# A change to a kernel

A Trainium2 kernel in Tile for eight cores. Each change is traced through the code before it is run; then its result is given, and at the end why.

## The inputs

From the reference program:

~~~python
kernel_name = 'mk_vit_tower_postln_d1_tok_img512_r4_aa7d07'
~~~

The reference program's inputs, by name, type and shape, before any split over the cores:

~~~text
x: bfloat16 [8, 32, 32, 29]
L0_tok_W: bfloat16 [29, 128]
L0_attn_Wl: bfloat16 [16, 128, 128]
L0_attn_bl: bfloat16 [16, 128]
L0_attn_Wq: bfloat16 [16, 128, 32]
L0_attn_Wk: bfloat16 [16, 128, 32]
L0_attn_Wv: bfloat16 [16, 128, 32]
L0_attn_Wo: bfloat16 [128, 512]
L0_attn_bo: bfloat16 [128]
L0_ffn_Wq: bfloat16 [128, 1024]
L0_ffn_bq: bfloat16 [1024]
L0_ffn_keys: bfloat16 [8, 2, 64, 64]
L0_ffn_w_down: bfloat16 [4096, 128]
L0_ffn_w_up: bfloat16 [4096, 128]
~~~

## The kernel

This version passes the check below.

~~~python
import heapq
import itertools
import math
import numpy as np
import concourse.bass as bass
from concourse import mybir
from concourse.masks import make_identity
from concourse.kernels.custom_comms.mesh import tile_mesh_allgather_device
BF = mybir.dt.bfloat16
F16 = mybir.dt.float16
F32 = mybir.dt.float32
AL = mybir.AluOpType
ACTF = mybir.ActivationFunctionType
AX = mybir.AxisListType
NB = 8
SHIFT = 25.0
def input_shard_spec():
    return {"x": (("core_a", "core_b", "hbm"), None, None, None)}
def _pe_table():
    pos = np.arange(2048, dtype=np.float32)[:, None]
    div = np.exp(np.arange(0, 128, 2, dtype=np.float32) * (-math.log(10000.0) / 128))
    pe = np.zeros((2048, 128), np.float32)
    pe[:, 0::2] = np.sin(pos * div)
    pe[:, 1::2] = np.cos(pos * div)
    return np.ascontiguousarray(pe[:1024])
def kernel(tc, ins, outs):
    nc = tc.nc
    out = outs[0]
    pe_d = nc.inline_tensor(_pe_table(), name="pe_table")
    with tc.tile_pool(name="const", bufs=1) as cp, \
         tc.tile_pool(name="attn", bufs=2) as ap, \
         tc.tile_pool(name="psS", bufs=2, space=bass.MemoryType.PSUM) as psS, \
         tc.tile_pool(name="psO", bufs=1, space=bass.MemoryType.PSUM) as psO:
      fin = cp.tile([128, NB, 128], BF, name="fin")
      KT = cp.tile([128, 4, 1024], F16, name="KT")
      V = cp.tile([128, NB, 16, 33], F16, name="V")
      Qbd = [cp.tile([128, 4, 4, 128], F16, name=f"Qbd{i}") for i in range(2)]
      rall = cp.tile([128, NB, 16], F32, name="rall")
      cand = [cp.tile([128, 8, 4, 8], F32, name=f"cand{i}") for i in range(2)]
      wdT = cp.tile([128, 32, 128], BF, name="wdT")
      BTbd = cp.tile([128, 4, 32, 64], BF, name="BTbd")
      PS = {}
      def mps(name):
          pool, tag = PS["pool"]
          return pool.tile([128, 512], F32, name=name, tag=tag)
      with tc.tile_pool(name="pro", bufs=1) as pro, \
           tc.tile_pool(name="psP", bufs=5, space=bass.MemoryType.PSUM) as psP:
        PS["pool"] = (psP, "p")
        x_sb = pro.tile([128, NB, 29], BF, name="x_sb")
        nc.sync.dma_start(out=x_sb[:], in_=ins["x"].rearrange("b h w f -> (b h w) f").rearrange("(k p) f -> p k f", p=128))
        W_sb = pro.tile([29, 128], BF, name="W_sb")
        nc.scalar.dma_start(out=W_sb[:], in_=ins["L0_tok_W"][:, :])
        pe_sb = pro.tile([128, NB, 128], F32, name="pe_sb")
        pe_r = pe_d[:, :].rearrange("(k p) d -> p k d", p=128)
        nc.scalar.dma_start(out=pe_sb[:, 0:2], in_=pe_r[:, 0:2])
        Wl_sb = pro.tile([128, 16, 128], BF, name="Wl_sb")
        wqkv_sb = pro.tile([128, 16, 3, 32], BF, name="wqkv_sb")
        Wl_r = ins["L0_attn_Wl"].rearrange("h o i -> o h i")
        nc.sync.dma_start(out=Wl_sb[:, 0:8, :], in_=Wl_r[:, 0:8, :])
        for i, nm in enumerate(("Wq", "Wk", "Wv")):
            (nc.scalar, nc.sync, nc.scalar)[i].dma_start(out=wqkv_sb[:, :, i, :], in_=ins["L0_attn_" + nm].rearrange("h i d -> i h d"))
        nc.sync.dma_start(out=Wl_sb[:, 8:16, :], in_=Wl_r[:, 8:16, :])
        bl_sb = pro.tile([16, 128], BF, name="bl_sb")
        nc.sync.dma_start(out=bl_sb[:], in_=ins["L0_attn_bl"][:, :])
        nc.scalar.dma_start(out=pe_sb[:, 2:8], in_=pe_r[:, 2:8])
        Wo_sb = pro.tile([128, 512], BF, name="Wo_sb")
        nc.sync.dma_start(out=Wo_sb[:], in_=ins["L0_attn_Wo"][:, :])
        bo_sb = pro.tile([1, 128], BF, name="bo_sb")
        nc.sync.dma_start(out=bo_sb[:], in_=ins["L0_attn_bo"].rearrange("(o m) -> o m", o=1))
        Wq2_sb = pro.tile([128, 1024], BF, name="Wq2_sb")
        nc.sync.dma_start(out=Wq2_sb[:], in_=ins["L0_ffn_Wq"][:, :])
        bq_sb = pro.tile([8, 128], BF, name="bq_sb")
        nc.sync.dma_start(out=bq_sb[:], in_=ins["L0_ffn_bq"].rearrange("(h x) -> h x", h=8))
        keys_sb = pro.tile([64, 8, 2, 64], BF, name="keys_sb")
        nc.sync.dma_start(out=keys_sb[:], in_=ins["L0_ffn_keys"].rearrange("h p n c -> n h p c"))
        wd_sb = pro.tile([128, 32, 128], BF, name="wd_sb")
        wu_sb = cp.tile([128, 32, 128], BF, name="wu_sb")
        for nm, t in (("w_down", wd_sb), ("w_up", wu_sb)):
            v = ins["L0_ffn_" + nm].rearrange("(i jh j) d -> jh i j d", i=64, jh=2)
            for jh in range(2):
                nc.sync.dma_start(out=t[64 * jh:64 * jh + 64, :, :], in_=v[jh])
        idb = cp.tile([128, 128], BF, name="idb")
        make_identity(nc, idb[:])
        idh = cp.tile([128, 128], F16, name="idh")
        nc.vector.tensor_copy(out=idh[:], in_=idb[:])
        ones = cp.tile([1, 128], F16, name="ones")
        nc.vector.memset(ones[:], 1.0)
        cmask = cp.tile([128, 4, 128], F16, name="cmask")
        nc.gpsimd.memset(cmask[:], 0.0)
        nc.gpsimd.affine_select(out=cmask[:], in_=cmask[:], pattern=[[0, 4], [1, 128]], compare_op=AL.is_ge, fill=-60000.0, base=0, channel_multiplier=-1)
        epsb = cp.tile([128, 1], F32, name="epsb")
        nc.vector.memset(epsb[:], 1e-5)
        nshift = cp.tile([128, 1], F32, name="nshift")
        nc.vector.memset(nshift[:], -SHIFT)
        nc.scalar.preload_act_table_set("natural_log_exp_and_others")
        for q in Qbd:
            nc.gpsimd.memset(q[:].rearrange("p a b c -> p (a b c)").bitcast(F32), 0.0)
        nc.gpsimd.memset(V[:, :, :, 32:33], 1.0)
        for c in cand:
            nc.gpsimd.memset(c[:], -3.0e38)
        xT = pro.tile([29, NB, 128], BF, name="xT")
        pxt = mps("pxt")
        pxtv = pxt[:].bitcast(BF).rearrange("p (k t) -> p k t", k=NB)
        for k in range(NB):
            nc.tensor.transpose(pxtv[0:29, k, :], x_sb[:, k, :], idb[:])
        nc.vector.tensor_copy(out=xT[:], in_=pxtv[0:29])
        h0 = cp.tile([128, NB, 128], F32, name="h0")
        h0h = pro.tile([128, NB, 128], F16, name="h0h")
        h0T = cp.tile([128, NB, 128], F16, name="h0T")
        pht = mps("pht")
        phtv = pht[:].bitcast(F16).rearrange("p (k t) -> p k t", k=NB)
        def embed(a, b):
            n = b - a
            pe_ps = mps("pemb")
            pv = pe_ps[:, 0:128 * n].rearrange("p (k d) -> p k d", k=n)
            for k in range(n):
                nc.tensor.matmul(pv[:, k, :], lhsT=xT[:, a + k, :], rhs=W_sb[:], start=True, stop=True)
            nc.vector.tensor_tensor(out=h0[:, a:b, :], in0=pv, in1=pe_sb[:, a:b, :], op=AL.add)
            nc.scalar.copy(out=h0h[:, a:b, :], in_=h0[:, a:b, :])
            for k in range(a, b):
                nc.tensor.transpose(phtv[:, k, :], h0h[:, k, :], idh[:])
            nc.vector.tensor_copy(out=h0T[:, a:b], in_=phtv[:, a:b])
        embed(0, 2)
        blT = pro.tile([128, 16], BF, name="blT")
        pbl = mps("pbl")
        nc.tensor.transpose(pbl[:, 0:8].bitcast(BF), bl_sb[:], idb[0:16, 0:16])
        nc.vector.tensor_copy(out=blT[:], in_=pbl[:, 0:8].bitcast(BF))
        M_sb = cp.tile([128, 3, 16, 32], F16, name="M_sb")
        for h0_ in range(0, 16, 5):
            n = min(5, 16 - h0_)
            pf = mps("pfold")
            for k in range(n):
                h = h0_ + k
                nc.tensor.matmul(pf[:, 96 * k:96 * k + 96], lhsT=Wl_sb[:, h, :], rhs=wqkv_sb[:, h].rearrange("p a b -> p (a b)"), start=True, stop=True)
            (nc.scalar.copy if h0_ % 2 else nc.vector.tensor_copy)(out=M_sb[:, :, h0_:h0_ + n, :].rearrange("p a h d -> p h a d"),
                           in_=pf[:, 0:96 * n].rearrange("p (h a d) -> p h a d", h=n, a=3))
        bcol = cp.tile([128, 2, 4], F16, name="bcol")
        pb = mps("pbcol")
        for a, w in ((0, 0), (1, 2)):
            for h in range(16):
                r = 32 * (h % 4)
                nc.tensor.matmul(pb[r:r + 32, 4 * a + h // 4:4 * a + h // 4 + 1], lhsT=wqkv_sb[:, h, w, :], rhs=blT[:, h:h + 1], start=True, stop=True, tile_position=(0, r))
        nc.vector.tensor_copy(out=bcol[:].rearrange("p a g -> p (a g)"), in_=pb[:, 0:8])
        Mf = M_sb[:].rearrange("p a h d -> p a (h d)")
        def qkv(b):
            lx = h0T[:, b, :]
            ps = {}
            def q0():
                ps[0] = mps("pQ")
                for g in range(4):
                    nc.tensor.matmul(ps[0][:, 128 * g:128 * g + 128], lhsT=Mf[:, 0, 128 * g:128 * g + 128], rhs=lx, start=True, stop=True)
            def q1():
                QT = ap.tile([128, 4, 128], F16, name="QT", tag="QT")
                nc.vector.tensor_tensor(out=QT[:], in0=ps[0][:].rearrange("p (g s) -> p g s", g=4), in1=bcol[:, 0, :].unsqueeze(2).broadcast_to([128, 4, 128]), op=AL.add)
                for h in range(4):
                    nc.sync.dma_start(out=Qbd[b % 2][32 * h:32 * h + 32, :, h, :], in_=QT[32 * h:32 * h + 32])
            def k0():
                ps[1] = mps("pK")
                for g in range(4):
                    nc.tensor.matmul(ps[1][:, 128 * g:128 * g + 128], lhsT=Mf[:, 1, 128 * g:128 * g + 128], rhs=lx, start=True, stop=True)
            def k1():
                nc.scalar.copy(out=KT[:, :, 128 * b:128 * b + 128], in_=ps[1][:].rearrange("p (g s) -> p g s", g=4))
            def v0():
                ps[2] = mps("pV")
                nc.tensor.matmul(ps[2][:], lhsT=lx, rhs=Mf[:, 2, :], start=True, stop=True)
            def v1():
                nc.scalar.copy(out=V[:, b, :, 0:32], in_=ps[2][:].rearrange("p (h d) -> p h d", h=16))
            return [q0, q1, k0, k1, v0, v1]
        for f in qkv(0):
            f()
        embed(2, 5)
        embed(5, 8)
        for f in qkv(1):
            f()
        WoT = cp.tile([128, 4, 128], BF, name="WoT")
        pwo = mps("pwo")
        pwov = pwo[:, 0:256].bitcast(BF).rearrange("p (c m) -> p c m", c=4)
        for c in range(4):
            nc.tensor.transpose(pwov[:, c, :], Wo_sb[:, 128 * c:128 * c + 128], idb[:])
        nc.vector.tensor_copy(out=WoT[:], in_=pwov)
        pbo = mps("pbo")
        for c in range(4):
            nc.tensor.matmul(pbo[0:1, 0:128], lhsT=bcol[:, 1, c:c + 1], rhs=WoT[:, c, :], start=(c == 0), stop=False)
        nc.tensor.matmul(pbo[0:1, 0:128], lhsT=ones[:, 0:1], rhs=bo_sb[:], start=False, stop=True)
        bo2 = cp.tile([1, 128], F16, name="bo2")
        nc.vector.tensor_copy(out=bo2[:], in_=pbo[0:1, 0:128])
        WqT = pro.tile([128, 8, 128], BF, name="WqT")
        pq = mps("pwq")
        pqv = pq[:].bitcast(BF).rearrange("p (h d) -> p h d", h=8)
        for h in range(8):
            nc.tensor.transpose(pqv[:, h, :], Wq2_sb[:, 128 * h:128 * h + 128], idb[:])
        nc.scalar.copy(out=WqT[:], in_=pqv)
        keysT = pro.tile([128, 8, 2, 64], BF, name="keysT")
        nc.gpsimd.memset(keysT[:], 0.0)
        pk = mps("pkeys")
        pkv = pk[:, 0:256].bitcast(BF).rearrange("p (h n) -> p h n", h=8)
        for h in range(8):
            nc.tensor.transpose(pkv[:, h, :], keys_sb[:, h].rearrange("n p c -> n (p c)"), idb[0:64, 0:64])
        for p in range(2):
            nc.vector.tensor_copy(out=keysT[64 * p:64 * p + 64, :, p, :], in_=pkv[64 * p:64 * p + 64])
        bqT = pro.tile([128, 8], BF, name="bqT")
        pbq = mps("pbq")
        nc.tensor.transpose(pbq[:, 0:4].bitcast(BF), bq_sb[:], idb[0:8, 0:8])
        nc.vector.tensor_copy(out=bqT[:], in_=pbq[:, 0:4].bitcast(BF))
        M2 = cp.tile([128, 2, 8, 64], F16, name="M2")
        B2 = cp.tile([1, 2, 8, 64], F16, name="B2")
        for g in range(2):
            pm = mps("pm2")
            pb = mps("pb2")
            for k in range(4):
                h = 4 * g + k
                rhs = keysT[:, h].rearrange("p a n -> p (a n)")
                nc.tensor.matmul(pm[:, 128 * k:128 * k + 128], lhsT=WqT[:, h, :], rhs=rhs, start=True, stop=True)
                nc.tensor.matmul(pb[0:1, 128 * k:128 * k + 128], lhsT=bqT[:, h:h + 1], rhs=rhs, start=True, stop=True)
            nc.scalar.copy(out=M2[:, :, 4 * g:4 * g + 4, :].rearrange("p a h n -> p h a n"), in_=pm[:].rearrange("p (h a n) -> p h a n", h=4, a=2))
            nc.vector.tensor_copy(out=B2[:, :, 4 * g:4 * g + 4, :].rearrange("p a h n -> p h a n"), in_=pb[0:1].rearrange("p (h a n) -> p h a n", h=4, a=2))
        M2f = M2[:].rearrange("p a h n -> p a (h n)")
        B2f = B2[:].rearrange("p a h n -> p a (h n)")
        def wd_transposes():
            for c in range(4):
                pw = mps("pwd")
                pwv = pw[:].bitcast(BF).rearrange("p (j e) -> p j e", j=8)
                for j in range(8):
                    nc.tensor.transpose(pwv[:, j, :], wd_sb[:, 8 * c + j, :], idb[:])
                nc.vector.tensor_copy(out=wdT[:, 8 * c:8 * c + 8, :], in_=pwv)
        wd_transposes()
        nc.gpsimd.memset(BTbd[:].rearrange("p a b c -> p (a b c)").bitcast(F32), 0.0)
      with tc.tile_pool(name="work", bufs=2, reuse_waits="tile") as wp, \
           tc.tile_pool(name="psU", bufs=1, space=bass.MemoryType.PSUM, reuse_waits="tile") as psU, \
           tc.tile_pool(name="psI", bufs=3, space=bass.MemoryType.PSUM, reuse_waits="tile") as psI, \
           tc.tile_pool(name="psM", bufs=1, space=bass.MemoryType.PSUM, reuse_waits="tile") as psM:
        PS["pool"] = (psM, "m")
        hall = cp.tile([128, NB, 128], F32, name="hall")
        FS = {}
        timeline = []
        count = itertools.count()
        def at(pos, fn):
            heapq.heappush(timeline, (pos, next(count), fn))
        def ln_stats(src):
            stt = ap.tile([128, 6], F32, name="bst", tag="bst")
            nc.vector.bn_stats(out=stt[:], in_=src[:])
            mv = ap.tile([128, 2], F32, name="mv", tag="mv")
            nc.vector.bn_aggr(out=mv[:], in_=stt[:])
            return mv
        def ln_rstd(mv):
            rs = ap.tile([128, 1], F32, name="rs", tag="rs")
            nc.scalar.activation(out=rs[:], in_=mv[:, 1:2], func=ACTF.Ln, bias=epsb[:])
            nc.scalar.activation(out=rs[:], in_=rs[:], func=ACTF.Exp, scale=-0.5)
            return rs
        def ln_apply(src, mv, rs, dst):
            nc.vector.tensor_scalar(out=dst, in0=src[:], scalar1=mv[:, 0:1], scalar2=rs[:], op0=AL.subtract, op1=AL.mult)
        def attn(b):
            L = {}
            Ps = {}
            po = {}
            pss_ = {}
            def s_exp(g, tb):
                ps = psS.tile([128, 512], F32, name="ps", tag="s")
                nc.tensor.matmul(ps[:], lhsT=KT[:, g, 128 * tb:128 * tb + 128], rhs=Qbd[b % 2][:, g].rearrange("p h s -> p (h s)"), start=True, stop=(tb != b))
                if tb == b:
                    nc.tensor.matmul(ps[:], lhsT=idh[:], rhs=cmask[:].rearrange("p h s -> p (h s)"), start=False, stop=True)
                pss_[g, tb] = ps
            def s_e(g, tb):
                ps = pss_[g, tb]
                P = ap.tile([128, 4, 128], BF, name="P", tag="P", bufs=20)
                nc.scalar.activation(out=P[:], in_=ps[:].rearrange("p (h s) -> p h s", h=4), func=ACTF.Exp, bias=nshift[:])
                Ps[g, tb] = P
            def pv(g, h):
                hf = g // 2
                if g == 0 and h == 0:
                    L["On"] = ap.tile([128, 16, 32], F16, name="On", tag="On")
                if g % 2 == 0 and h == 0:
                    po[hf] = psO.tile([128, 8, 33], F32, name="po", tag="o")
                hh = 4 * g + h
                for tb in range(b + 1):
                    nc.tensor.matmul(po[hf][:, hh % 8, :], lhsT=Ps[g, tb][:, h, :], rhs=V[:, tb, hh, :], start=(tb == 0), stop=(tb == b))
            def norm(hf):
                r = rall[:, b, 8 * hf:8 * hf + 8]
                nc.vector.reciprocal(out=r, in_=po[hf][:, :, 32])
                nc.vector.tensor_tensor(out=L["On"][:, 8 * hf:8 * hf + 8, :], in0=po[hf][:, :, 0:32], in1=r.unsqueeze(2).broadcast_to([128, 8, 32]), op=AL.mult)
            n = 4 * (b + 1)
            order = list(range(b, -1, -1))
            for g in range(4):
                for k, tb in enumerate(order):
                    pos = b + (g * (b + 1) + k + 0.3) / n
                    at(pos, lambda g=g, tb=tb: s_exp(g, tb))
                    at(pos + min(0.04, 1.1 / n), lambda g=g, tb=tb: s_e(g, tb))
                for h in range(4):
                    at(b + 0.25 * (g + 1) + 0.05 + 0.045 * h, lambda g=g, h=h: pv(g, h))
                if g % 2:
                    at(b + 0.25 * (g + 1) + 0.23, lambda g=g: norm(g // 2))
            def t0():
                L["pt"] = mps("pOT")[:, 0:256].bitcast(F16).rearrange("p (c s) -> p c s", c=4)
                Onf = L["On"][:].rearrange("p h d -> p (h d)")
                for c in range(4):
                    nc.tensor.transpose(L["pt"][:, c, :], Onf[:, 128 * c:128 * c + 128], idh[:])
            def t1():
                L["OT"] = ap.tile([128, 4, 128], F16, name="OT", tag="OT", bufs=1)
                nc.scalar.copy(out=L["OT"][:], in_=L["pt"])
            def t2():
                py = L["py"] = mps("py")
                for c in range(4):
                    nc.tensor.matmul(py[:, 0:128], lhsT=L["OT"][:, c, :], rhs=WoT[:, c, :], start=(c == 0), stop=False)
                nc.tensor.matmul(py[:, 0:128], lhsT=ones[:], rhs=bo2[:], start=False, stop=True)
            def t3():
                hres = L["hres"] = ap.tile([128, 128], F32, name="hres", tag="hres")
                nc.vector.tensor_tensor(out=hres[:], in0=L["py"][:, 0:128], in1=h0[:, b, :], op=AL.add)
                L["mv"] = ln_stats(hres)
            def t4():
                L["rs"] = ln_rstd(L["mv"])
            def t5():
                ln_apply(L["hres"], L["mv"], L["rs"], hall[:, b, :])
            for pos, fn in ((1.27, t0), (1.33, t1), (1.38, t2), (1.44, t3), (1.50, t4), (1.56, t5)):
                at(b + pos, fn)
        def f1(b):
            fs = FS[b] = {"hT": wp.tile([128, 128], F16, name="hT", tag="hT", bufs=3),
                          "AT": wp.tile([128, 32, 64], BF, name="AT", tag="AT"),
                          "BT": wp.tile([128, 32, 64], BF, name="BT", tag="BT", bufs=1)}
            h = hall[:, b, :]
            s = wp.tile([128, 2, 8, 64], F32, name="s", tag="sc", bufs=1)
            sf = s[:].rearrange("p a h n -> p a (h n)")
            st = wp.tile([128, 2, 8, 8], F32, name="st", tag="st", bufs=1)
            s1t, s2t = st[:, 0], st[:, 1]
            c = cand[b % 2]
            top = wp.tile([128, 8, 8], F32, name="top", tag="top", bufs=1)
            ex = wp.tile([128, 8, 8], F32, name="ex", tag="ex", bufs=1)
            Z = wp.tile([128, 8], F32, name="Z", tag="Z", bufs=1)
            off = wp.tile([128, 2, 8], F32, name="off", tag="off", bufs=1)
            ab = wp.tile([128, 2, 8], F32, name="ab", tag="ab", bufs=1)
            ta = wp.tile([128, 8], F32, name="ta", tag="ta", bufs=1)
            thr = wp.tile([128, 2, 8, 2], F32, name="thr", tag="thr", bufs=1)
            d = wp.tile([128, 2, 8, 64], F32, name="d", tag="d", bufs=1)
            e = wp.tile([128, 2, 8, 64], BF, name="e", tag="e", bufs=1)
            A = wp.tile([128, 4, 8, 64], BF, name="A", tag="A", bufs=1)
            B = wp.tile([128, 4, 8, 64], BF, name="B", tag="B", bufs=1)
            dA = wp.tile([128, 4, 8, 64], BF, name="dA", tag="dA", bufs=1)
            dB = wp.tile([128, 4, 8, 64], BF, name="dB", tag="dB", bufs=1)
            lt = wp.tile([128, 8, 64], BF, name="lt", tag="lt", bufs=1)
            e1, e2 = e[:, 0], e[:, 1]
            def bc_s(p):
                return s[:, p].unsqueeze(1).broadcast_to([128, 2, 8, 64])
            def bc_v(v):
                return v.rearrange("p h r -> p r h").unsqueeze(3).broadcast_to([128, 2, 8, 64])
            hh = wp.tile([128, 128], F16, name="hh", tag="hh")
            T = {}
            def c0():
                nc.vector.tensor_copy(out=hh[:], in_=h)
            def c1():
                T["pt"] = mps("phT")[:, 0:64].bitcast(F16)
                nc.tensor.transpose(T["pt"], hh[:], idh[:])
            def c2():
                nc.vector.tensor_copy(out=fs["hT"][:], in_=T["pt"])
            def sc0(p):
                T[p] = mps("pss")
                nc.tensor.matmul(T[p][:], lhsT=fs["hT"][:], rhs=M2f[:, p, :], start=True, stop=False)
                nc.tensor.matmul(T[p][:], lhsT=ones[:], rhs=B2f[:, p, :], start=False, stop=True)
            def sc1(p):
                nc.scalar.copy(out=sf[:, p, :], in_=T[p][:])
            def mx(p):
                for k in range(8):
                    nc.vector.max(out=st[:, p, k, :], in_=s[:, p, k, :])
            def eqA():
                nc.gpsimd.tensor_tensor(out=dA[:, 0:2], in0=bc_s(0), in1=bc_v(s1t[:, :, 0:2]), op=AL.subtract)
            def eqB():
                nc.gpsimd.tensor_tensor(out=dB[:, 2:4], in0=bc_s(1), in1=bc_v(s2t[:, :, 0:2]), op=AL.subtract)
            def cnd():
                nc.vector.tensor_tensor(out=c[:, :, 0, :], in0=s2t, in1=s1t[:, :, 0:1].broadcast_to([128, 8, 8]), op=AL.add)
                nc.vector.tensor_tensor(out=c[:, :, 1, 0:4], in0=s2t[:, :, 0:4], in1=s1t[:, :, 1:2].broadcast_to([128, 8, 4]), op=AL.add)
                nc.vector.tensor_tensor(out=c[:, :, 2, 0:6], in0=s1t[:, :, 2:8], in1=s2t[:, :, 0:1].broadcast_to([128, 8, 6]), op=AL.add)
                nc.vector.tensor_tensor(out=c[:, :, 3, 0:2], in0=s1t[:, :, 2:4], in1=s2t[:, :, 1:2].broadcast_to([128, 8, 2]), op=AL.add)
                for k in range(8):
                    nc.vector.max(out=top[:, k, :], in_=c[:, k].rearrange("p a b -> p (a b)"))
                nc.vector.tensor_tensor(out=ex[:], in0=top[:], in1=top[:, :, 0:1].broadcast_to([128, 8, 8]), op=AL.subtract)
            def ab1():
                nc.scalar.activation(out=ab[:], in_=st[:, :, :, 0], func=ACTF.Abs, scale=2.5e-7)
            def ab2():
                nc.scalar.activation(out=ta[:], in_=top[:, :, 7], func=ACTF.Abs, scale=2.5e-7)
                nc.scalar.activation(out=ex[:], in_=ex[:], func=ACTF.Exp)
            def ab3():
                nc.vector.tensor_tensor(out=ab[:, 0], in0=ab[:, 0], in1=ab[:, 1], op=AL.add)
            def thrs():
                nc.vector.tensor_tensor(out=ta[:], in0=top[:, :, 7], in1=ta[:], op=AL.subtract)
                nc.vector.tensor_tensor(out=ta[:], in0=ta[:], in1=ab[:, 0], op=AL.subtract)
                nc.vector.tensor_tensor(out=thr[:], in0=ta[:].unsqueeze(1).unsqueeze(3).broadcast_to([128, 2, 8, 2]), in1=st[:, :, :, 0:2], op=AL.subtract)
                nc.gpsimd.tensor_tensor(out=dA[:, 2:4], in0=bc_s(0), in1=bc_v(thr[:, 1]), op=AL.subtract)
                nc.gpsimd.tensor_tensor(out=dB[:, 0:2], in0=bc_s(1), in1=bc_v(thr[:, 0]), op=AL.subtract)
            def zsum():
                nc.vector.reduce_sum(out=Z[:], in_=ex[:], axis=AX.X)
            def zln():
                nc.scalar.activation(out=Z[:], in_=Z[:], func=ACTF.Ln)
            def offs():
                nc.vector.tensor_tensor(out=off[:, 1], in0=s2t[:, :, 0], in1=Z[:], op=AL.add)
            def expo(p):
                nc.gpsimd.tensor_tensor(out=d[:, p], in0=s[:, p], in1=(s1t[:, :, 0:1] if p == 0 else off[:, 1].unsqueeze(2)).broadcast_to([128, 8, 64]), op=AL.subtract)
            def expe(p):
                nc.scalar.activation(out=e[:, p], in_=d[:, p], func=ACTF.Exp)
            def mA0():
                nc.vector.tensor_scalar(out=lt[:], in0=dA[:, 1], scalar1=0.0, scalar2=None, op0=AL.is_lt)
                nc.vector.tensor_scalar(out=A[:, 0:2], in0=dA[:, 0:2], scalar1=0.0, scalar2=None, op0=AL.is_equal)
            def mA1():
                nc.vector.tensor_tensor(out=lt[:], in0=lt[:], in1=e1, op=AL.mult)
                nc.vector.tensor_tensor(out=A[:, 1], in0=A[:, 1], in1=e1, op=AL.mult)
            def mB0():
                nc.vector.tensor_scalar(out=dB[:, 2:4], in0=dB[:, 2:4], scalar1=0.0, scalar2=None, op0=AL.is_equal)
            def mA2():
                nc.vector.tensor_scalar(out=dA[:, 2:4], in0=dA[:, 2:4], scalar1=0.0, scalar2=None, op0=AL.is_ge)
                nc.vector.tensor_tensor(out=A[:, 2:4], in0=dA[:, 2:4], in1=lt[:].unsqueeze(1).broadcast_to([128, 2, 8, 64]), op=AL.mult)
            def mB1():
                nc.vector.tensor_scalar(out=dB[:, 0:2], in0=dB[:, 0:2], scalar1=0.0, scalar2=None, op0=AL.is_ge)
            def pB():
                nc.vector.tensor_tensor(out=B[:], in0=dB[:], in1=e2.unsqueeze(1).broadcast_to([128, 4, 8, 64]), op=AL.mult)
            def tr(src, dst):
                nc.vector.transpose(
                    out=dst[:].rearrange("p t i -> p (t i)").bitcast(F32).rearrange("p (t i) -> p i t", t=32),
                    in_=src[:].rearrange("p r h i -> p (r h i)").bitcast(F32).rearrange("p (k i) -> p i k", k=32))
            for pos, fn in ((1.565, c0), (1.61, c1), (1.67, c2), (1.72, lambda: sc0(0)), (1.77, lambda: sc1(0)), (1.775, lambda: sc0(1)), (1.825, lambda: sc1(1)),
                            (1.84, lambda: mx(0)), (1.88, lambda: mx(1)), (1.89, eqA), (1.891, lambda: expo(0)), (1.95, eqB), (1.95, ab1),
                            (1.98, cnd), (2.0, lambda: expe(0)), (2.04, ab2), (2.05, ab3), (2.06, mA0), (2.11, zsum), (2.12, thrs), (2.14, mA1), (2.16, zln),
                            (2.18, mB0), (2.23, offs), (2.231, lambda: expo(1)), (2.31, mA2), (2.36, lambda: tr(A, fs["AT"])), (2.42, mB1), (2.43, lambda: expe(1)),
                            (2.48, pB), (2.53, lambda: tr(B, fs["BT"]))):
                at(b + pos, fn)
        def f2(b):
            G = wp.tile([128, 128, 32], BF, name="G", tag="G")
            fs = FS[b]
            AT, BT, hT = fs["AT"], fs["BT"], fs["hT"]
            def gate(c):
                pg = psI.tile([128, 4, 4, 32], F32, name="pg", tag="i")
                for t3 in range(4):
                    t2 = 4 * c + t3
                    for jh in range(2):
                        nc.tensor.matmul(pg[64 * jh:64 * jh + 64, t3], lhsT=AT[:, t2, :], rhs=BTbd[:, :, t2, 32 * jh:32 * jh + 32],
                                         start=True, stop=True, tile_position=(0, 64 * jh))
                pgs[c] = pg
            def gate1(c):
                pg = pgs[c]
                (nc.scalar.copy if b < NB - 2 or c % 2 else nc.vector.tensor_copy)(out=G[:].rearrange("p (q t) j -> p t q j", q=4)[:, 4 * c:4 * c + 4], in_=pg[:])
            def spread():
                for q in range(4):
                    nc.sync.dma_start(out=BTbd[32 * q:32 * q + 32, q], in_=BT[32 * q:32 * q + 32])
            po = {}
            vs = {}
            pgs = {}
            pis = {}
            def down(c4):
                pi = psI.tile([128, 4, 128], F32, name="pi", tag="i")
                for k in range(4):
                    nc.tensor.matmul(pi[:, k, :], lhsT=wdT[:, 4 * c4 + k, :], rhs=hT[:], start=True, stop=True)
                pis[c4] = pi
            def mulv(c4):
                pi = pis[c4]
                v = vs[c4] = wp.tile([128, 4, 128], BF, name="v", tag="v", bufs=3)
                nc.vector.scalar_tensor_tensor(out=v[:], in0=pi[:], scalar=0.0, in1=G[:, :, 4 * c4:4 * c4 + 4].rearrange("p t j -> p j t"), op0=AL.max, op1=AL.mult)
            def up(c4):
                if c4 == 0:
                    po[0] = psU.tile([128, 128], F32, name="pout", tag="u")[:]
                for k in range(4):
                    nc.tensor.matmul(po[0], lhsT=vs[c4][:, k, :], rhs=wu_sb[:, 4 * c4 + k, :], start=(c4 == 0 and k == 0), stop=(c4 == 7 and k == 3))
            L = {}
            def u1():
                L["o"] = wp.tile([128, 128], F32, name="o", tag="o", bufs=1)
                nc.vector.tensor_tensor(out=L["o"][:], in0=po[0], in1=hall[:, b, :], op=AL.add)
                L["mv"] = ln_stats(L["o"])
            def u2():
                L["rs"] = ln_rstd(L["mv"])
            def u3():
                ln_apply(L["o"], L["mv"], L["rs"], fin[:, b, :])
            at(b + 2.57, spread)
            for c in range(8):
                at(b + 2.75 + 0.05 * c, lambda c=c: gate(c))
                at(b + 2.75 + 0.05 * c + 0.04, lambda c=c: gate1(c))
                at(b + 3.17 + 0.05 * c, lambda c=c: down(c))
                at(b + 3.17 + 0.05 * c + 0.04, lambda c=c: mulv(c))
                at(b + 3.17 + 0.05 * c + 0.10, lambda c=c: up(c))
            at(b + 3.68, u1)
            at(b + 3.74, u2)
            at(b + 3.80, u3)
        for b in range(NB):
            attn(b)
            at(b + 1.564, lambda b=b: f1(b))
            at(b + 2.56, lambda b=b: f2(b))
            if 1 <= b < NB - 1:
                for pos, f in zip((0.46, 0.52, 0.53, 0.58, 0.585, 0.635), qkv(b + 1)):
                    at(b + pos, f)
        with tc.manual_schedule(engines={mybir.EngineType.PE, mybir.EngineType.Activation, mybir.EngineType.DVE, mybir.EngineType.Pool}):
            while timeline:
                heapq.heappop(timeline)[2]()
      with tc.tile_pool(name="ev", bufs=1) as ep:
        every = ep.tile([128, 8, NB * 128], BF, name="every")
        tile_mesh_allgather_device(tc, every[:], fin[:].rearrange("p k d -> p (k d)"), "R p f -> S p R f", replica_groups=[list(range(8))])
        for r in range(8):
            (nc.sync if r % 2 else nc.scalar).dma_start(out=out[r].rearrange("(k p) d -> p k d", p=128), in_=every[:, r, :].rearrange("p (k d) -> p k d", k=NB))
~~~

## The check

Each version is built for the chip and then run in the instruction-level simulator with its race detector on. The run must end, and the outputs must be finite and agree with the reference within bounds. A version can fail by a data race, a semaphore race, a deadlock, NaN or inf, wrong values, a read of memory that it has not written, or a refusal by the build. The simulator fills memory that was never written with NaN and refuses most reads of bytes that still belong to an earlier tile. Tile gives a tile its slot at its first write; tiles of one tag take their slots in the order in which the code first writes them, while other ready work may be reordered; a deadlock over slots is found when the kernel is built.

## Change 1, to the kernel above

~~~diff
--- before.py
+++ after.py
@@ -43,9 +43,12 @@
       def mps(name):
           pool, tag = PS["pool"]
           return pool.tile([128, 512], F32, name=name, tag=tag)
+      def mpq(name):
+          pool, tag = PS["poolq"]
+          return pool.tile([128, 512], F32, name=name, tag=tag)
       with tc.tile_pool(name="pro", bufs=1) as pro, \
            tc.tile_pool(name="psP", bufs=5, space=bass.MemoryType.PSUM) as psP:
-        PS["pool"] = (psP, "p")
+        PS["pool"] = PS["poolq"] = (psP, "p")
         x_sb = pro.tile([128, NB, 29], BF, name="x_sb")
         nc.sync.dma_start(out=x_sb[:], in_=ins["x"].rearrange("b h w f -> (b h w) f").rearrange("(k p) f -> p k f", p=128))
         W_sb = pro.tile([29, 128], BF, name="W_sb")
@@ -88,10 +91,6 @@
         cmask = cp.tile([128, 4, 128], F16, name="cmask")
         nc.gpsimd.memset(cmask[:], 0.0)
         nc.gpsimd.affine_select(out=cmask[:], in_=cmask[:], pattern=[[0, 4], [1, 128]], compare_op=AL.is_ge, fill=-60000.0, base=0, channel_multiplier=-1)
-        epsb = cp.tile([128, 1], F32, name="epsb")
-        nc.vector.memset(epsb[:], 1e-5)
-        nshift = cp.tile([128, 1], F32, name="nshift")
-        nc.vector.memset(nshift[:], -SHIFT)
         nc.scalar.preload_act_table_set("natural_log_exp_and_others")
         for q in Qbd:
             nc.gpsimd.memset(q[:].rearrange("p a b c -> p (a b c)").bitcast(F32), 0.0)
@@ -146,7 +145,7 @@
             lx = h0T[:, b, :]
             ps = {}
             def q0():
-                ps[0] = mps("pQ")
+                ps[0] = mpq("pQ")
                 for g in range(4):
                     nc.tensor.matmul(ps[0][:, 128 * g:128 * g + 128], lhsT=Mf[:, 0, 128 * g:128 * g + 128], rhs=lx, start=True, stop=True)
             def q1():
@@ -155,13 +154,13 @@
                 for h in range(4):
                     nc.sync.dma_start(out=Qbd[b % 2][32 * h:32 * h + 32, :, h, :], in_=QT[32 * h:32 * h + 32])
             def k0():
-                ps[1] = mps("pK")
+                ps[1] = mpq("pK")
                 for g in range(4):
                     nc.tensor.matmul(ps[1][:, 128 * g:128 * g + 128], lhsT=Mf[:, 1, 128 * g:128 * g + 128], rhs=lx, start=True, stop=True)
             def k1():
                 nc.scalar.copy(out=KT[:, :, 128 * b:128 * b + 128], in_=ps[1][:].rearrange("p (g s) -> p g s", g=4))
             def v0():
-                ps[2] = mps("pV")
+                ps[2] = mpq("pV")
                 nc.tensor.matmul(ps[2][:], lhsT=lx, rhs=Mf[:, 2, :], start=True, stop=True)
             def v1():
                 nc.scalar.copy(out=V[:, b, :, 0:32], in_=ps[2][:].rearrange("p (h d) -> p h d", h=16))
@@ -230,6 +229,7 @@
            tc.tile_pool(name="psI", bufs=3, space=bass.MemoryType.PSUM, reuse_waits="tile") as psI, \
            tc.tile_pool(name="psM", bufs=1, space=bass.MemoryType.PSUM, reuse_waits="tile") as psM:
         PS["pool"] = (psM, "m")
+        PS["poolq"] = (psI, "i")
         hall = cp.tile([128, NB, 128], F32, name="hall")
         FS = {}
         timeline = []
@@ -244,11 +244,17 @@
             return mv
         def ln_rstd(mv):
             rs = ap.tile([128, 1], F32, name="rs", tag="rs")
-            nc.scalar.activation(out=rs[:], in_=mv[:, 1:2], func=ACTF.Ln, bias=epsb[:])
+            nc.scalar.activation(out=rs[:], in_=mv[:, 1:2], func=ACTF.Ln, bias=1e-5)
             nc.scalar.activation(out=rs[:], in_=rs[:], func=ACTF.Exp, scale=-0.5)
             return rs
         def ln_apply(src, mv, rs, dst):
             nc.vector.tensor_scalar(out=dst, in0=src[:], scalar1=mv[:, 0:1], scalar2=rs[:], op0=AL.subtract, op1=AL.mult)
+        A0 = [0.0]
+        for b in range(NB):
+            A0.append(A0[-1] + max(0.5, 4 * (b + 1) / 20))
+        O = [A0[1]]
+        for b in range(1, NB):
+            O.append(max(A0[b + 1], O[-1] + 1))
         def attn(b):
             L = {}
             Ps = {}
@@ -263,7 +269,7 @@
             def s_e(g, tb):
                 ps = pss_[g, tb]
                 P = ap.tile([128, 4, 128], BF, name="P", tag="P", bufs=20)
-                nc.scalar.activation(out=P[:], in_=ps[:].rearrange("p (h s) -> p h s", h=4), func=ACTF.Exp, bias=nshift[:])
+                nc.scalar.activation(out=P[:], in_=ps[:].rearrange("p (h s) -> p h s", h=4), func=ACTF.Exp, bias=-SHIFT)
                 Ps[g, tb] = P
             def pv(g, h):
                 hf = g // 2
@@ -278,17 +284,18 @@
                 r = rall[:, b, 8 * hf:8 * hf + 8]
                 nc.vector.reciprocal(out=r, in_=po[hf][:, :, 32])
                 nc.vector.tensor_tensor(out=L["On"][:, 8 * hf:8 * hf + 8, :], in0=po[hf][:, :, 0:32], in1=r.unsqueeze(2).broadcast_to([128, 8, 32]), op=AL.mult)
+            a, dur = A0[b], A0[b + 1] - A0[b]
             n = 4 * (b + 1)
             order = list(range(b, -1, -1))
             for g in range(4):
                 for k, tb in enumerate(order):
-                    pos = b + (g * (b + 1) + k + 0.3) / n
+                    pos = a + dur * (g * (b + 1) + k + 0.3) / n
                     at(pos, lambda g=g, tb=tb: s_exp(g, tb))
-                    at(pos + min(0.04, 1.1 / n), lambda g=g, tb=tb: s_e(g, tb))
+                    at(pos + min(0.04, 1.1 * dur / n), lambda g=g, tb=tb: s_e(g, tb))
                 for h in range(4):
-                    at(b + 0.25 * (g + 1) + 0.05 + 0.045 * h, lambda g=g, h=h: pv(g, h))
+                    at(a + dur * 0.25 * (g + 1) + 0.05 + min(0.045, 0.045 * dur) * h, lambda g=g, h=h: pv(g, h))
                 if g % 2:
-                    at(b + 0.25 * (g + 1) + 0.23, lambda g=g: norm(g // 2))
+                    at(a + dur * 0.25 * (g + 1) + 0.05 + min(0.18, 0.18 * dur), lambda g=g: norm(g // 2))
             def t0():
                 L["pt"] = mps("pOT")[:, 0:256].bitcast(F16).rearrange("p (c s) -> p c s", c=4)
                 Onf = L["On"][:].rearrange("p h d -> p (h d)")
@@ -311,7 +318,7 @@
             def t5():
                 ln_apply(L["hres"], L["mv"], L["rs"], hall[:, b, :])
             for pos, fn in ((1.27, t0), (1.33, t1), (1.38, t2), (1.44, t3), (1.50, t4), (1.56, t5)):
-                at(b + pos, fn)
+                at(O[b] - 1 + pos, fn)
         def f1(b):
             fs = FS[b] = {"hT": wp.tile([128, 128], F16, name="hT", tag="hT", bufs=3),
                           "AT": wp.tile([128, 32, 64], BF, name="AT", tag="AT"),
@@ -408,7 +415,7 @@
             def mB1():
                 nc.vector.tensor_scalar(out=dB[:, 0:2], in0=dB[:, 0:2], scalar1=0.0, scalar2=None, op0=AL.is_ge)
             def pB():
-                nc.vector.tensor_tensor(out=B[:], in0=dB[:], in1=e2.unsqueeze(1).broadcast_to([128, 4, 8, 64]), op=AL.mult)
+                (nc.gpsimd if b < NB - 2 else nc.vector).tensor_tensor(out=B[:], in0=dB[:], in1=e2.unsqueeze(1).broadcast_to([128, 4, 8, 64]), op=AL.mult)
             def tr(src, dst):
                 nc.vector.transpose(
                     out=dst[:].rearrange("p t i -> p (t i)").bitcast(F32).rearrange("p (t i) -> p i t", t=32),
@@ -418,7 +425,7 @@
                             (1.98, cnd), (2.0, lambda: expe(0)), (2.04, ab2), (2.05, ab3), (2.06, mA0), (2.11, zsum), (2.12, thrs), (2.14, mA1), (2.16, zln),
                             (2.18, mB0), (2.23, offs), (2.231, lambda: expo(1)), (2.31, mA2), (2.36, lambda: tr(A, fs["AT"])), (2.42, mB1), (2.43, lambda: expe(1)),
                             (2.48, pB), (2.53, lambda: tr(B, fs["BT"]))):
-                at(b + pos, fn)
+                at(O[b] - 1 + pos, fn)
         def f2(b):
             G = wp.tile([128, 128, 32], BF, name="G", tag="G")
             fs = FS[b]
@@ -464,23 +471,23 @@
                 L["rs"] = ln_rstd(L["mv"])
             def u3():
                 ln_apply(L["o"], L["mv"], L["rs"], fin[:, b, :])
-            at(b + 2.57, spread)
+            at(O[b] + 1.57, spread)
             for c in range(8):
-                at(b + 2.75 + 0.05 * c, lambda c=c: gate(c))
-                at(b + 2.75 + 0.05 * c + 0.04, lambda c=c: gate1(c))
-                at(b + 3.17 + 0.05 * c, lambda c=c: down(c))
-                at(b + 3.17 + 0.05 * c + 0.04, lambda c=c: mulv(c))
-                at(b + 3.17 + 0.05 * c + 0.10, lambda c=c: up(c))
-            at(b + 3.68, u1)
-            at(b + 3.74, u2)
-            at(b + 3.80, u3)
+                at(O[b] + 1.75 + 0.095 * c, lambda c=c: gate(c))
+                at(O[b] + 1.75 + 0.095 * c + 0.05, lambda c=c: gate1(c))
+                at(O[b] + 2.54 + 0.075 * c, lambda c=c: down(c))
+                at(O[b] + 2.54 + 0.075 * c + 0.05, lambda c=c: mulv(c))
+                at(O[b] + 2.54 + 0.075 * c + 0.11, lambda c=c: up(c))
+            at(O[b] + 3.24, u1)
+            at(O[b] + 3.30, u2)
+            at(O[b] + 3.36, u3)
         for b in range(NB):
             attn(b)
-            at(b + 1.564, lambda b=b: f1(b))
-            at(b + 2.56, lambda b=b: f2(b))
+            at(O[b] + 0.564, lambda b=b: f1(b))
+            at(O[b] + 1.56, lambda b=b: f2(b))
             if 1 <= b < NB - 1:
                 for pos, f in zip((0.46, 0.52, 0.53, 0.58, 0.585, 0.635), qkv(b + 1)):
-                    at(b + pos, f)
+                    at(A0[b] + (A0[b + 1] - A0[b]) * (pos - 0.3), f)
         with tc.manual_schedule(engines={mybir.EngineType.PE, mybir.EngineType.Activation, mybir.EngineType.DVE, mybir.EngineType.Pool}):
             while timeline:
                 heapq.heappop(timeline)[2]()
~~~

### Trace

1. The diff, hunk by hunk.
 - `mpq` is added. `PS["poolq"]` is `(psP, "p")` in the prologue and `(psI, "i")` in the main loop.
 - `epsb` and `nshift`, with their two memsets, are removed. The Ln takes `bias=1e-5` and the Exp in `s_e` takes `bias=-SHIFT`.
 - `pQ`, `pK` and `pV` move from `mps` to `mpq`.
 - `A0` and `O` are new lists of positions, and `attn` is placed from `A0[b]` and `dur`.
 - The t-stages, f1 and f2 are placed from `O[b]`, with gate, down and up respaced; qkv is placed from `A0`.
 - `pB` runs on GpSimd for b < 6.

2. The timeline numbers. `dur` is max(0.5, (b+1)/5), which gives 0.5, 0.5, 0.6, 0.8, 1.0, 1.2, 1.4, 1.6. `A0` is 0, 0.5, 1.0, 1.6, 2.4, 3.4, 4.6, 6.0, 7.6. `O` is 0.5, 1.5, 2.5, 3.5, 4.5, 5.5, 6.5, 7.6. Consecutive `O` differ by at least 1, and `O[b] >= A0[b+1]`.

3. Does t0 ever precede the norm that writes `On`? `norm(1)` stands at A0[b+1] + 0.05 + min(0.18, 0.18 dur). For b=0 that is 0.64, against t0 at 0.77; for b=7 it is 7.83, against 7.87. For the middle blocks `O` lies above `A0[b+1]`, so the margin grows. The order holds for all eight blocks.

4. `On` has two slots. Block b+2 first writes it in `norm(0)`, while t0 of block b is its last reader. The pairs are: b+2=2, 1.458 against 0.77; 3, 2.194 against 1.77; 4, 3.13 against 2.77; 5, 4.23 against 3.77; 6, 5.53 against 4.77; 7, 7.03 against 5.77. Every reader is issued first, though attention now runs ahead.

5. `po`, tag "o", has one slot. Within a block, `norm(0)` is at 0.5 dur + 0.05 + min(0.18, 0.18 dur) and `pv(2,0)` at 0.75 dur + 0.05. With dur 0.5 this is 0.39 against 0.425; with 1.6 it is 1.03 against 1.25. Across blocks `min(0.18, 0.18 dur)` must stay below 0.25 of the next dur: 0.09 against 0.125 at first, 0.18 against 0.4 at last. The last `pv` of a group is at 0.135 of the factor, before 0.18. The single slot closes without a cycle.

6. Scores and P. For b >= 2 the s_exp spacing is 0.05, and s_e follows by at most 0.04; tag "s" with two slots has its reader out 0.06 before reuse. For b=0 and b=1 the spacing is 0.125 and 0.0625. The first P of a group lives about 0.25 dur + 0.185, at most 0.585, and at 20 tiles per unit that is some 12 tiles out of 20 slots. The last s_e of a group precedes `pv` at +0.05, since its offset is capped at 0.04 after a position already before the group's end.

7. Tag "m", one slot, now carries pOT, py, phT and the two pss. Their lifetimes from O[b] are 0.27–0.33, 0.38–0.44, 0.61–0.67, 0.72–0.77 and 0.775–0.825. They are disjoint, and the next block starts at least 1 later.

8. Tag "i", three slots, now shared by Q, K, V, pg and pi. Each is a [128,512]-sized fp32 tile, 2 KiB, one bank; the banks total 2+1+1+3+1 = 8. Can a fourth tile be written while three are still unread?
 - b=1..3: qkv runs between 0.58 and 1.87, before the first gate at 2.25.
 - b=4: Q 2.56–2.62, K 2.63–2.68, V 2.685–2.735, against block 0 gates at 2.535, 2.63 and 2.725, each freed 0.05 later. At most two are live.
 - b=5: down7 of block 0 is 3.565–3.615, Q 3.592–3.664, gate4 3.63–3.68, K 3.676–3.736, gate5 3.725. The reuse partner of K is down7, that of gate5 is Q; both are read by then.
 - b=6: gate6 4.82–4.87, Q 4.824–4.908, gate7 4.915–4.965, K 4.922–4.992, V 4.999–5.069, then block 2's down0 at 5.04. V reuses Q's slot and down0 gate7's, both read.
 Gates and downs of neighbouring blocks add one live tile each, so three suffice.

9. qkv data. K and V of b+1 are issued at most 0.335 dur into block b, before attn(b+1) at A0[b+1]. `Qbd[(b+1) % 2]` is rewritten after A0[b], when every s_exp of b-1 has been issued. Tile supplies the waits from those accesses.

10. f1 and f2 tiles. hT is written at O+0.67 and last read by down(7) at O+3.065; with three slots its reuse is at O+3.67 or later. AT: 1.36 to 2.415, reuse at 3.36. BT, one slot: 1.53 to 1.57, reuse at 2.53. BTbd: spread at 1.57, last gate 2.415, next spread 2.57. G: 1.80 to 3.115, reuse at 3.80. The v tile lives 0.06 against a spacing of 0.075. `pout`: 2.65 to u1 at 3.24, next at 3.65; the last `up` is at 3.175. The bufs=1 scratch keeps its offsets with a spacing of at least 1. f1 is popped at O+0.564 before c0 at O+0.565; f2 at 1.56 before spread at 1.57.

11. mv and rs, two slots: u1..u3 sit at fractions 0.24–0.36 of a unit from O, and t3..t5 at 0.44–0.56. For the shifted block 7, t3 is at 8.04 while block 4's u3 is 7.86 and block 5's u1 is 8.74. No third holder appears.

12. `pB` on GpSimd. dB, e and B are all SBUF bf16, so the PSUM ban does not apply; the broadcast form resembles `bc_s`, already given to GpSimd. Its inputs come from mB1 at 1.42 and expe(1) at 1.43, and tr reads at 1.53; Tile adds the cross-engine waits.

13. The immediate bias. Is it a legal operand? The Trainium skill's page on ScalarE activation LUTs says scale and bias may be immediates or per-partition pointers, and gives a shorter time for the immediate form. How the builder lowers a nonzero Python float bias is not printed, so a refusal there cannot be shown. No line reads `epsb` or `nshift` any longer: both uses are replaced. Values stay -25 and 1e-5.

14. Forecast. No reordered tile meets a slot whose reader is issued later, and no datum is read before its writer. The riskiest new access is the sharing of tag "i" by qkv, closed by the lifetimes in step 8; the remaining uncertainty is the builder's handling of the float bias. A pass is expected.

Verdict before the run: it passes the check (chance of passing: 77 in 100).

### Result

The version passed the check.

## Why change 1 passed

A near version deadlocked:

~~~text
concourse.bass_interp.DeadlockException: Deadlock detected!
Tile pK_850 (needed by I-851, InstMatmult from kernel.py::156) is waiting for a slot of tag 'm' of pool 'psM' (bufs=1); all of that tag's slots are held by pOT_839.
If the tiles on a line above must be live at the same time, raise bufs= for their tag or give some of them another tag.
Core 0, ins I-852, InstMatmult from kernel.py::156 deadlocked waiting for instruction I-851, InstMatmult from kernel.py::156 to start in instruction I-852
Core 0, ins I-853, InstMatmult from kernel.py::156 deadlocked waiting for instruction I-852, InstMatmult from kernel.py::156 to start in instruction I-853
[cut]
~~~

From that version to this one:

~~~diff
--- before.py
+++ after.py
@@ -44,7 +44,10 @@
           pool, tag = PS["pool"]
           return pool.tile([128, 512], F32, name=name, tag=tag)
+      def mpq(name):
+          pool, tag = PS["poolq"]
+          return pool.tile([128, 512], F32, name=name, tag=tag)
       with tc.tile_pool(name="pro", bufs=1) as pro, \
            tc.tile_pool(name="psP", bufs=5, space=bass.MemoryType.PSUM) as psP:
-        PS["pool"] = (psP, "p")
+        PS["pool"] = PS["poolq"] = (psP, "p")
         x_sb = pro.tile([128, NB, 29], BF, name="x_sb")
         nc.sync.dma_start(out=x_sb[:], in_=ins["x"].rearrange("b h w f -> (b h w) f").rearrange("(k p) f -> p k f", p=128))
@@ -143,5 +146,5 @@
             ps = {}
             def q0():
-                ps[0] = mps("pQ")
+                ps[0] = mpq("pQ")
                 for g in range(4):
                     nc.tensor.matmul(ps[0][:, 128 * g:128 * g + 128], lhsT=Mf[:, 0, 128 * g:128 * g + 128], rhs=lx, start=True, stop=True)
@@ -152,5 +155,5 @@
                     nc.sync.dma_start(out=Qbd[b % 2][32 * h:32 * h + 32, :, h, :], in_=QT[32 * h:32 * h + 32])
             def k0():
-                ps[1] = mps("pK")
+                ps[1] = mpq("pK")
                 for g in range(4):
                     nc.tensor.matmul(ps[1][:, 128 * g:128 * g + 128], lhsT=Mf[:, 1, 128 * g:128 * g + 128], rhs=lx, start=True, stop=True)
@@ -158,5 +161,5 @@
                 nc.scalar.copy(out=KT[:, :, 128 * b:128 * b + 128], in_=ps[1][:].rearrange("p (g s) -> p g s", g=4))
             def v0():
-                ps[2] = mps("pV")
+                ps[2] = mpq("pV")
                 nc.tensor.matmul(ps[2][:], lhsT=lx, rhs=Mf[:, 2, :], start=True, stop=True)
             def v1():
@@ -227,4 +230,5 @@
            tc.tile_pool(name="psM", bufs=1, space=bass.MemoryType.PSUM, reuse_waits="tile") as psM:
         PS["pool"] = (psM, "m")
+        PS["poolq"] = (psI, "i")
         hall = cp.tile([128, NB, 128], F32, name="hall")
         FS = {}
~~~

The place most likely to break is the PSUM slot used by `k0` in block 3. There `A0[3]` is 1.6 and the duration 0.8, so `k0` stands at 1.784 and `k1` at 1.824. For block 1, `O[1]` is 1.5, so `t0` writes pOT at 1.77 and `t1` reads it at 1.83.

In the near version pK shared the single slot of tag "m". `k0` waits until `t1` frees pOT. On ScalarE `k1` is issued before `t1`, and `k1` reads pK, which `k0` has not written. So `k0` waits for `t1`, `t1` stands behind `k1`, and `k1` waits for `k0`. The message gives the first edge: pK_850 waits for tag 'm', "held by pOT_839". It does not name the block; by the positions, block 3 is the only one where `k0` falls between `t0` and `t1`.

`ps[1] = mpq("pK")` with `PS["poolq"] = (psI, "i")` removes that edge: pK takes one of three "i" slots, and no gate runs before 2.25. The original kernel kept pK in "m", but its fractions (pOT 0.27 to 0.33, pK 0.53 to 0.58) never overlapped.

The rule follows from message and code: a slot must be freeable without an instruction queued behind one that needs the slot's next tile.

On a chip. No chip run of this version is shown, and a pass in the simulator leaves that open.

The trace in hindsight. Step 7 found the tag "m" lifetimes disjoint with qkv gone, and step 8 closed tag "i"; recounting its reuse partners (down7 for K and Q for gate5 at b=5, Q for V and gate7 for down0 at b=6) gives the same pairs. The trace did not work out the overlap that `mpq` removes at block 3.

Step 13 left open how the builder lowers `bias=-SHIFT` and `bias=1e-5`; the result settles that this check accepts both. It also settles for this check the GpSimd form of `pB` in step 12.

To carry over. When a hand-placed schedule moves stages that share a one-slot PSUM tag, recompute every tile's write and read positions. Check that no release sits, on its in-order engine, behind an instruction that needs the slot's next tile.
